# A change to a kernel

A Trainium2 kernel in raw Bass. Each change is traced through the code before it is run; then its result is given, and at the end why.

## The inputs

From the reference program:

~~~python
kernel_name = 'mk_gnn_resnorm_d2_gnn_r16_c739b2'
~~~

The reference program's inputs, by name, type and shape:

~~~text
x: float32 [6250, 256]
src: int32 [100000]
dst: int32 [100000]
edge_attr_64: float32 [100000, 64]
L0_gnn_W1: float32 [320, 256]
L0_gnn_b1: float32 [256]
L0_gnn_W2: float32 [256, 256]
L0_gnn_b2: float32 [256]
L0_gnn_Wg: float32 [320, 256]
L0_gnn_bg: float32 [256]
L0_gnn_gamma: float32 [256]
L0_gnn_beta: float32 [256]
L1_gnn_W: float32 [256, 256]
L1_gnn_b: float32 [256]
~~~

## The kernel

This version passes the check below. Parts that the changes do not touch are left out, as marked.

~~~python
import math
from contextlib import ExitStack
import numpy as np
import concourse.bass as bass
import concourse.mybir as mybir
P = 128
GROUP = 512
TILES = 4
STEP = 2 * TILES
HOP_SLOTS = 4
HOP_STEP = HOP_SLOTS * TILES
CHUNK = 7
P_SLOTS = 4
EPS = 1e-5
DENSE = 106
BLOCKS = 3
# ... lines 17 to 25 stand in the diff
BF16 = mybir.dt.bfloat16
I32 = mybir.dt.int32
ALU = mybir.AluOpType
ACT = mybir.ActivationFunctionType
AX = mybir.AxisListType
ds = bass.ds
def wait_count(engine, semaphore, count):
    if not isinstance(count, int) or count > 0:
        engine.wait_ge(semaphore, count)
def over_tiles(engine, step, first, last, turns, per=STEP):
# ... lines 36 to 42 left out
def ahead(i, u, lag, per=STEP):
    turn, place = i + (u + lag) // per, (u + lag) % per
    return turn, place, per * turn + place, per // TILES * turn + place // TILES
class Dense:
# ... lines 47 to 49 left out
        self.lower = [math.floor(self.scale * max(n - SLACK, 0) ** 2) - 1 for n in range(self.tiles + 1)]
        self.upper = [math.ceil(self.scale * (n + SLACK) ** 2) + 1 for n in range(self.tiles + 1)]
        self.span = BLOCKS * P
        self.first, self.last, self.start = [], [], [0]
# ... lines 54 to 57 left out
        self.entries = self.start[-1]
        self.blocks = BLOCKS * len(WIDTHS)
        self.steps = self.blocks * blocks
        self.per_block = blocks
    def entry(self, e):
        k = max(k for k in range(len(WIDTHS)) if self.start[k] <= e)
        return k, self.first[k] + e - self.start[k]
    def complete(self, m):
        k = m // BLOCKS
        return self.start[k] + max(n for n in range(self.first[k], self.last[k] + 1)
                                   if self.lower[n] < P * (m + 1)) - self.first[k]
    def touches(self, e):
        k, n = self.entry(e)
# ... lines 71 to 94 stand in the diff
def gnn_kernel(nc, x, src, dst, edge_attr, W1, b1, W2, b2, Wg, bg, gamma, beta, Wl, bl, out):
    N, H = x.shape
    E, DE = edge_attr.shape
    KC = H // P
    H2 = 2 * H
    NG = -(-E // GROUP)
    R = NG // 2
    HR = NG // HOP_SLOTS
    NT = NG * TILES
    OVERLAP = NG * GROUP - E
    NB = -(-N // P)
    NC = NB // CHUNK
    TAIL = N - (NB - 1) * P
    HD = H + 1
    HP = H + 2
# ... lines 110 to 114 left out
    plan = Dense(N, E, NB)
    ND, NE, NM = plan.tiles, plan.entries, plan.blocks
    DR = DENSE // 2
    SPARSE = NG - DENSE
    HALF = (NB + 1) // 2
    WIDEST = max(WIDTHS)
    PITCH = plan.span + WIDEST
    assert DENSE % 2 == 0 and 2 * HALF == NB + 1 and HALF * WIDEST <= 512 and (RUN + 1) * P < 2048
    entry_ends, step_ends = plan.turns(SPARSE)
# ... lines 124 to 128 left out
    counts_saved = nc.dram_tensor("counts_saved", (NM, P, NB, P), F16, kind="Internal").ap()
    with ExitStack() as ctx:
        def sb(name, shape, dt=F32):
            return ctx.enter_context(nc.sbuf_tensor(name, shape, dt))
# ... lines 133 to 139 stand in the diff
            return nc.alloc_sbuf_tensor_at(name, shape, dt, offset=arena_at + offset).ap()
        w_e_hi = at("w_e_hi", 0, [P, H2], F32R)
        w_e_lo = at("w_e_lo", 2048, [P, H2], F32R)
        w_2_hi = at("w_2_hi", 4096, [P, KC, H], F32R)
# ... lines 144 to 160 left out
        src_i, low_i, high_i = (scratch(n, k, I32) for k, n in enumerate(("src_i", "low_i", "high_i")))
        dst_c, high_c, min_c, span_c, dense_a = (scratch(n, k + 3) for k, n in enumerate(
            ("dst_c", "high_c", "min_c", "span_c", "dense_a")))
        dense_b, dense_v = (scratch(n, k) for k, n in enumerate(("dense_b", "dense_v")))
# ... lines 165 to 175 stand in the diff
        far_rows = at("far_rows", 115072, [P, TILES, H])
        logit_rows_t = at("logit_rows", 0, [P, 4, H])
        expo = at("expo", 4096, [P, 2, H])
        w_l_turned = at("w_l_turned", 6144, [P, KC, H])
# ... lines 180 to 189 left out
        wide = sb("wide", [P, (NB + 1) * WIDEST], F16)
        place_i = sb("place_i", [P, 1], I32)
        place = sb("place", [P, 1])
        place_f = sb("place_f", [P, 1])
        block_starts = sb("block_starts", [P, NB])
# ... lines 195 to 208 left out
        min_rows, span_rows = (setup_room[:, 512 * k:512 * k + 8 * DR].rearrange("p (j r) -> p j r", j=8)
                               for k in range(1, 3))
        base_rows, base_lo = (setup_room[:, 1536 + 2 * R * k:1536 + 2 * R * (k + 1)].rearrange(
# ... lines 212 to 223 stand in the diff
        code_base_i = code_base[:, :].bitcast(I32)
        first_row = sb("first_row", [P, NG])
        next_row = sb("next_row", [P, NG])
        agg = sb("agg", [P, NB + 1, HP])
        root = sb("root", [P, NB])
# ... lines 229 to 235 stand in the diff
        w_l = start_room[:, H2:H2 + KC * H].rearrange("p (k n) -> p k n", k=KC)
        w_2 = start_room[:, 2 * H2:3 * H2].rearrange("p (k n) -> p k n", k=KC)
        w_l_store = start_room[:, 3 * H2:3 * H2 + KC * H]
# ... lines 239 to 241 left out
        stats = spare[:, 0:84].rearrange("p (n t k) -> p n t k", n=2, k=6)
        moments = spare[:, 84:280].rearrange("p (n c t k) -> p n c t k", n=2, c=NC, k=2)
        scale = spare[:, 280:378].rearrange("p (n c t) -> p n c t", n=2, c=NC)
# ... lines 245 to 250 stand in the diff
        xa_turned xa_ready p_product p_ready core_opened
        ea_rounded ea_turned ea_ready hidden_product hidden_upper hidden_ready
        gate_product gate_added gate_ready core_seeded core_done msg_ready hot_ready scattered row_added agg_added
        slow_hot slow_scattered slow_added
# ... lines 255 to 261 stand in the diff
        S = {n: sem(n) for n in names}
        for c in range(NC):
            S[f"x_loaded{c}"] = sem(f"x_loaded{c}")
            S[f"x3_moved{c}"] = sem(f"x3_moved{c}")
        for k in range(2):
            for n in ("hot_ready scattered row_added agg_added slow_hot slow_scattered slow_added multiplied dense_half "
                      "dense_added part_upper part_rest part_middle part_ready").split():
                S[f"h{k}_{n}"] = sem(f"h{k}_{n}")
# ... lines 270 to 273 left out
        for j in range(BLOCKS):
            S[f"counts_kept{j}"] = sem(f"counts_kept{j}")
# ... lines 276 to 289 left out
        def at_group(stage, i, s, lag):
            turn, slot = i + (s + lag) // 2, (s + lag) % 2
# ... lines 292 to 296 left out
        def ea_pieces(s, odd, upper):
            first = DE * ((odd + (not upper)) % 2)
# ... lines 299 to 301 left out
        def column(table, t):
            return table[:, t:t + 1] if isinstance(t, int) else table[:, ds(t, 1)]
# ... lines 304 to 306 left out
        def chunk_pieces(c):
            first = CHUNK * c
            whole = CHUNK - (c == NC - 1)
            pieces = [(slice(P * first, P * (first + whole)), slice(0, P), slice(first, first + whole))]
# ... lines 311 to 317 left out
        def by_block(table, rows):
            count = rows.stop - rows.start
# ... lines 320 to 329 stand in the diff
                sp.dma_start(to, of).then_inc(S["rows_loaded"], 16)
            def load_x(c):
                for rows, parts_of, tiles in chunk_pieces(c):
                    sp.dma_start(agg[parts_of, tiles, 0:H], by_block(x, rows)).then_inc(S[f"x_loaded{c}"], 16)
# ... lines 334 to 368 left out
            for c in range(NC):
# ... lines 370 to 373 left out
                for rows, parts_of, tiles in chunk_pieces(c):
                    sp.dma_start(by_block(hop_table[0], rows), agg[parts_of, tiles, 0:H]).then_inc(S["hop_stored0"], 16)
# ... lines 376 to 411 left out
        def _(pool):
# ... lines 413 to 476 left out
        def _(pe):
# ... lines 478 to 526 left out
            def turn_w():
                pe.wait_ge(S["setup_loaded"], 16 * SETUP_LOADS)
                for o in range(KC):
                    for k in range(KC):
                        at = (k * KC + o) * P
# ... lines 532 to 562 left out
            def hidden_product(turn, s, g):
                pe.wait_ge(S["ea_ready"], 2 * (g + 1))
                pe.wait_ge(S[f"p_gathered{s}"], 16 * TILES * (turn + 1))
                for k in range(KC):
                    columns = slice(k * P, (k + 1) * P)
# ... lines 568 to 593 left out
            def scatter(rows_of, columns, ready, hop, turn, u, t, g):
# ... lines 595 to 598 left out
                if j == 0:
                    pe.wait_ge(S[hop + "hot_ready"], g + 1)
                    wait_count(pe, S[hop + "agg_added"], g)
                nc.tensor.matmul(banks[:, 6, 0:columns], hot[:, u % STEP, :], rows_of(u), start=j == 0,
                                 stop=j == TILES - 1).then_inc(S[hop + "scattered"], 1)
            def scatter_anywhere(rows_of, columns, ready, hop, turn, u, t, g):
# ... lines 605 to 610 left out
                pe.sem_inc(S["slow_begun"], 1)
# ... lines 612 to 620 left out
                for _ in range(TILES):
                    pe.sem_inc(S[hop + "scattered"], 1)
# ... lines 623 to 627 left out
            def edge_steps(scatter_stage):
                def step(i, s):
# ... lines 630 to 634 left out
                over_groups(pe, step, -3, NG)
            in_order = pe.value_load(fits[0:1, 0:1], min_val=0, max_val=1)
            with pe.If(in_order):
                edge_steps(scatter)
# ... lines 639 to 652 stand in the diff
                    pe.wait_ge(S["column_added"], plan.complete(m) + 1)
                if b == 0 and k == 1:
                    pe.wait_ge(S[f"counts_back{m % BLOCKS}"], 16 * (m // BLOCKS + 1))
                if b == 0:
                    wait_count(pe, S[f"h{k}_dense_added"], m - 1)
# ... lines 658 to 685 left out
            def gather_far(k, g):
                for j in range(TILES):
                    n = TILES * (DENSE * k + g) + j
                    pe.wait_ge(S["far_ready"], n + 1)
                    nc.tensor.matmul(banks[:, 5, 0:P], ones[:, :], hot[:, TILES, :], start=True, stop=True).then_inc(
                        S["far_spread"], 1)
                    def add_block(b, first, final):
# ... lines 693 to 699 stand in the diff
                    with pe.Fori(1, NB - 1) as b:
                        add_block(b, False, False)
                    add_block(NB - 1, False, True)
                pe.wait_ge(S["far_copied"], TILES * (DENSE * k + g) + TILES)
            def scatter_everywhere(k, g, rows_of):
                pe.sem_inc(S["slow_begun"], 1)
                with pe.Fori(0, NB) as w:
                    pe.wait_ge(S[f"h{k}_slow_hot"], g * NB + w + 1)
                    for j in range(TILES):
                        last = nc.tensor.matmul(banks[:, 6, 0:H], hot[:, j, :], rows_of(j), start=j == 0,
                                                stop=j == TILES - 1)
                    last.then_inc(S[f"h{k}_slow_scattered"], 1)
# ... lines 712 to 719 stand in the diff
                    gather_far(k, g)
                    scatter_everywhere(k, g, lambda j: far_rows[:, j, :])
                if k == 1:
                    pe.sem_inc(S["h1_multiplied"], NM)
                def scatter_near(i, n):
                    pe.wait_ge(S[f"h{k}_gathered{n}"], 16 * TILES * (i + 1))
                    scatter_everywhere(k, DENSE + HOP_SLOTS * i + n, lambda j: hop_rows[:, n, j, :])
                    for _ in range(TILES):
                        pe.sem_inc(S[f"h{k}_scattered"], 1)
# ... lines 729 to 752 left out
            pe.wait_ge(S["h1_dense_added"], NM)
# ... lines 754 to 760 left out
        def _(act):
            def load(to, of, done):
                act.dma_start(to, of).then_inc(S[done], 16)
# ... lines 764 to 783 left out
            def store_p(t):
                act.wait_ge(S["p_ready"], t + 1)
                count = P if t < NB - 1 else TAIL
# ... lines 787 to 808 left out
            def open_gate(turn, s, g):
                for half in range(2):
                    act.wait_ge(S["gate_added"], 2 * g + half + 1)
                    rows = gate[:, 2 * half:2 * half + 2, :]
                    nc.scalar.activation(rows, rows, ACT.Sigmoid).then_inc(S["gate_ready"], 1)
            def step(i, s):
# ... lines 815 to 821 left out
            act.wait_ge(S["agg_added"], NG)
            nc.scalar.activation(root[:, :], agg[:, 0:NB, H], ACT.Sqrt, bias=ones[:, 0:1]).then_inc(S["deg_rooted"], 1)
            def deviations(n, c):
                act.wait_ge(S["moments_ready"], CHUNK * (2 * c + n + 1))
                nc.scalar.activation(scale[:, n, c, :], moments[:, n, c, :, 1], ACT.Sqrt, bias=eps[:, :]).then_inc(
                    S["deviations_ready"], 1)
            def second_norm(c):
                act.wait_ge(S["shifts_ready"], c + 1)
                for j in range(CHUNK):
                    nc.scalar.activation(x3[:, CHUNK * c + j, :], node[:, c % 2, j, :], ACT.Identity,
                                         scale=scale[:, 1, c, j:j + 1], bias=shift[:, 1, c, j:j + 1]).then_inc(
                        S["x3_ready"], 1)
            def scale_g(c):
                act.wait_ge(S["dinv_made"], 1)
                act.wait_ge(S["x3_ready"], CHUNK * (c + 1))
                for t in range(CHUNK * c, CHUNK * (c + 1)):
                    nc.scalar.activation(agg[:, t, 0:H], x3[:, t, :], ACT.Copy, scale=dinv[:, t:t + 1]).then_inc(
                        S["g_ready"], 1)
            def upper_part(k, c):
                tiles = slice(CHUNK * c, CHUNK * (c + 1))
                if k == 0:
                    act.wait_ge(S["g_ready"], CHUNK * (c + 1))
                    for kept in range(NC):
                        if H3 * 2 * CHUNK * (c + 1) > X3_AT + H * 4 * CHUNK * kept:
                            act.wait_ge(S[f"x3_moved{kept}"], 16 * (chunk_copies(kept) + KEPT))
                else:
                    act.wait_ge(S["hop_scaled"], (CHUNK * (c + 1) + 1) // 2)
                    act.wait_ge(S["hop_scaled_act"], CHUNK * (c + 1) // 2)
                nc.scalar.copy(parts[:, tiles, 0:H], agg[:, tiles, 0:H]).then_inc(S[f"h{k}_part_upper"], 1)
            def middle_part(k, c):
                tiles = slice(CHUNK * c, CHUNK * (c + 1))
# ... lines 853 to 892 stand in the diff
                nc.scalar.activation(agg[:, t, 0:H], agg[:, t, 0:H], ACT.Copy, scale=dinv_square[:, t:t + 1]).then_inc(
                    S["hop_scaled_act"], 1)
            for c in range(NC + 1):
                if c < NC:
# ... lines 897 to 924 left out
        def _(dve):
            done = [0]
            def then(instruction):
                done[0] += 1
                instruction.then_inc(S["self_dve"], 1)
                dve.wait_ge(S["self_dve"], done[0])
# ... lines 931 to 954 left out
            for of, to in ((tile_min, min_rows), (tile_span, span_rows)):
                last = nc.vector.tensor_tensor(to[0:DR, :, :], ident[0:DR, 0:DR].unsqueeze(1).to_broadcast([DR, STEP, DR]),
                                               of[0:DR, :].unsqueeze(2).to_broadcast([DR, STEP, DR]), ALU.mult)
            last.then_inc(S["min_spread"], 1)
            def bias_p(t):
                dve.wait_ge(S["p_product"], t + 1)
                wait_count(dve, S[f"p_stored{t % P_SLOTS}"], 16 * (t // P_SLOTS))
                nc.vector.tensor_tensor(p_t[:, t % P_SLOTS, :], banks[:, 2 + t % 2, :], bias_in[:, :],
                                        ALU.add).then_inc(S["p_ready"], 1)
# ... lines 964 to 988 left out
            def code_segment(k):
# ... lines 990 to 992 left out
                base, code = code_base[:, ours], code_c[:, ours]
# ... lines 994 to 997 left out
                then(nc.vector.scalar_tensor_tensor(out=code, in0=high_c[:, tiles], scalar=float(WIDTHS[k]), in1=base,
                                                    op0=ALU.mult, op1=ALU.subtract))
                then(nc.vector.scalar_tensor_tensor(out=code, in0=code, scalar=1.0, in1=of_segment, op0=ALU.add, op1=ALU.add))
                then(nc.vector.scalar_tensor_tensor(out=code, in0=of_segment, scalar=0.0, in1=code, op0=ALU.is_ge,
                                                    op1=ALU.mult))
# ... lines 1003 to 1008 stand in the diff
                then(nc.vector.scalar_tensor_tensor(out=bad[:, n:m], in0=of, scalar=float(limit), in1=bad[:, n:m], op0=op,
                                                    op1=ALU.add))
            def check_positions():
                then(nc.vector.memset(bad, 0.0))
# ... lines 1013 to 1029 left out
            def check_steps():
                then(nc.vector.tensor_tensor(some[:, 0:ND - 1], least[:, 1:ND], least[:, 0:ND - 1], ALU.subtract))
                for k, width in enumerate(WIDTHS):
                    end = min(plan.last[k] + 1, ND - 1)
# ... lines 1034 to 1036 left out
            def decide():
# ... lines 1038 to 1041 left out
                nc.vector.tensor_copy(code_base_i, code_base[:, :]).then_inc(S["fits_known"], 1)
# ... lines 1043 to 1067 left out
            for t in range(NB):
# ... lines 1069 to 1085 left out
                    check_spans()
                if t == CHUNK + 13:
                    check_steps()
# ... lines 1089 to 1094 stand in the diff
                dve.wait_ge(S[f"p_stored{s}"], 16 * -(-(NB - s) // P_SLOTS))
            dve.wait_ge(S["p_product"], NB)
            dve.wait_ge(S["agg_cleared"], 4)
# ... lines 1098 to 1105 left out
            def lower_hidden(k):
                def stage(turn, s, g):
                    dve.wait_ge(S["hidden_upper"], 2 * g + k + 1)
                    nc.vector.scalar_tensor_tensor(out=hidden_lo[:, k, :], in0=banks[:, k, :], scalar=0.0,
                                                   in1=hidden_hi[:, k, :].bitcast(F32), op0=ALU.max,
                                                   op1=ALU.subtract).then_inc(S["hidden_ready"], 1)
                return stage
            def add_gate(turn, s, g):
                wait_count(dve, S["msg_ready"], 2 * g)
                for half in range(2):
                    dve.wait_ge(S["gate_product"], 2 * g + half + 1)
                    tiles = slice(2 * half, 2 * half + 2)
                    nc.vector.tensor_tensor(gate[:, tiles, :], banks[:, 2 + half, :].rearrange("p (j n) -> p j n", j=2),
                                            gathered[:, s, tiles, H:H2], ALU.add).then_inc(S["gate_added"], 1)
            def message(turn, s, g):
                wait_count(dve, S["scattered"], TILES * (g - 1))
                for half in range(2):
                    dve.wait_ge(S["core_done"], 2 * g + half + 1)
                    dve.wait_ge(S["gate_ready"], 2 * g + half + 1)
                    u = TILES * s + 2 * half
                    nc.vector.tensor_tensor(msg[:, u:u + 2, 0:H], banks[:, 4 + half, :].rearrange("p (j n) -> p j n", j=2),
                                            gate[:, 2 * half:2 * half + 2, :], ALU.mult).then_inc(S["msg_ready"], 1)
            def one_hot(hop, turn, u, t, g):
# ... lines 1129 to 1131 left out
                columns = lo_t[:, t:t + TILES] if isinstance(t, int) else lo_t[:, ds(t, TILES)]
                nc.vector.tensor_tensor(hot[:, u % STEP:u % STEP + TILES, :],
                                        iota[:, :].unsqueeze(1).to_broadcast([P, TILES, P]),
                                        columns.unsqueeze(2).to_broadcast([P, TILES, P]),
                                        ALU.is_equal).then_inc(S[hop + "hot_ready"], 1)
            def add_window(columns, hop, turn, u, t, g):
# ... lines 1138 to 1142 left out
                at = (base_row[0:1, s, pair_of:pair_of + 1] if isinstance(turn, int)
# ... lines 1144 to 1147 left out
                for later, takes, done in ((0, first_row, "row_added"), (1, next_row, "agg_added")):
                    where = block_of(agg, row + later, columns)
# ... lines 1150 to 1153 left out
            def add_anywhere(columns, hop, turn, u, t, g):
# ... lines 1155 to 1159 left out
                with dve.Fori(0, NB) as w:
# ... lines 1161 to 1167 left out
                    where = block_of(agg, w, columns)
# ... lines 1169 to 1171 left out
                dve.sem_inc(S[hop + "agg_added"], 1)
            def edge_steps(hot_stage, add_stage):
                def step(i, s):
# ... lines 1175 to 1185 left out
            with dve.Else():
                dve.sem_inc(S["slow_added"], 1)
# ... lines 1188 to 1190 left out
            nc.vector.tensor_tensor(dinv_square[:, :], dinv[:, :], dinv[:, :], ALU.mult).then_inc(S["dinv_made"], 1)
            def statistics(n, c):
                for j in range(CHUNK):
                    if n == 1:
                        dve.wait_ge(S["node_scaled"], 2 * CHUNK * c + CHUNK + j + 1)
                    rows = agg[:, CHUNK * c + j, 0:H] if n == 0 else node[:, c % 2, j, :]
                    nc.vector.bn_stats(stats[:, n, j, :], rows).then_inc(S["node_stats"], 1)
                for j in range(CHUNK):
                    dve.wait_ge(S["node_stats"], CHUNK * (2 * c + n) + j + 1)
                    nc.vector.bn_aggr(moments[:, n, c, j, :], stats[:, n, j, :]).then_inc(S["moments_ready"], 1)
            def reciprocals(n, c):
                dve.wait_ge(S["deviations_ready"], 2 * c + n + 1)
                then(nc.vector.reciprocal(scale[:, n, c, :], scale[:, n, c, :]))
            def first_norm(c):
                dve.wait_ge(S["moments_ready"], CHUNK * (2 * c + 1))
                wait_count(dve, S["h0_part_ready"], c - 1)
                for j in range(CHUNK):
                    nc.vector.scalar_tensor_tensor(out=node[:, c % 2, j, :], in0=agg[:, CHUNK * c + j, 0:H],
                                                   scalar=moments[:, 0, c, j, 0:1], in1=gamma_all, op0=ALU.subtract,
                                                   op1=ALU.mult).then_inc(S["node_scaled"], 1)
                dve.wait_ge(S["beta_added"], c + 1)
                for j in range(CHUNK):
                    dve.wait_ge(S["node_scaled"], 2 * CHUNK * c + j + 1)
                    nc.vector.scalar_tensor_tensor(out=node[:, c % 2, j, :], in0=node[:, c % 2, j, :],
                                                   scalar=scale[:, 0, c, j:j + 1], in1=x3[:, CHUNK * c + j, :], op0=ALU.mult,
                                                   op1=ALU.add).then_inc(S["node_scaled"], 1)
            def less_mean(c):
# ... lines 1218 to 1242 stand in the diff
                if k:
                    dve.wait_ge(S["h0_multiplied"], BLOCKS * (k - 1) + plan.touches(e) + 1)
                    for j in range(plan.touches(e) + 1):
                        dve.wait_ge(S[f"counts_kept{j}"], 16 * k)
# ... lines 1247 to 1268 stand in the diff
                                        lo_t[:, t:t + TILES].unsqueeze(2).to_broadcast([P, TILES, P]),
                                        ALU.is_equal).then_inc(S[f"h{k}_hot_ready"], 1)
            def add_hop(k, turn):
# ... lines 1272 to 1277 left out
                for later, takes, done_of in ((0, first_row, "row_added"), (1, next_row, "agg_added")):
                    where = block_of(agg, row + later, H)
                    nc.vector.scalar_tensor_tensor(out=where, in0=banks[:, 6 + turn % 2, 0:H], scalar=takes[:, g:g + 1],
                                                   in1=where, op0=ALU.mult, op1=ALU.add).then_inc(S[f"h{k}_{done_of}"], 1)
# ... lines 1282 to 1303 stand in the diff
                        if place_in == PLACES // 2:
                            add_hop(k, turn - 1)
# ... lines 1306 to 1314 left out
            def gather_far(k, g):
                far = hot[:, TILES, :]
                for j in range(TILES):
# ... lines 1318 to 1320 left out
                    nc.vector.tensor_scalar(far, ident[:, :], -1.0, None, ALU.mult).then_inc(S["far_signed"], 1)
                    dve.wait_ge(S["far_signed"], 3 * n + 1)
                    nc.vector.tensor_copy(place_f[:, :], column(src_t, TILES * g + j)).then_inc(S["far_signed"], 1)
                    dve.wait_ge(S["far_signed"], 3 * n + 2)
                    nc.vector.tensor_scalar(far, far, place_f[:, 0:1], None, ALU.mult).then_inc(S["far_ready"], 1)
                    dve.sem_inc(S["far_signed"], 1)
                    dve.wait_ge(S["far_spread"], n + 1)
# ... lines 1328 to 1334 stand in the diff
                    nc.vector.tensor_copy(far_rows[:, j, :], banks[:, 4, 0:H]).then_inc(S["far_copied"], 1)
                dve.wait_ge(S["far_copied"], TILES * (DENSE * k + g) + TILES)
            def add_everywhere(k, g):
                hop_of = f"h{k}_"
                dve.sem_inc(S["slow_begun"], 1)
                with dve.Fori(0, NB) as w:
# ... lines 1341 to 1346 left out
                    where = block_of(agg, w, H)
                    nc.vector.tensor_tensor(where, where, banks[:, 6, 0:H], ALU.add).then_inc(S[hop_of + "slow_added"], 1)
                dve.wait_ge(S[hop_of + "slow_added"], (g + 1) * NB + 1)
            def hop_anywhere(k):
# ... lines 1351 to 1358 stand in the diff
                with dve.Fori(DENSE, NG) as g:
                    add_everywhere(k, g)
                    dve.sem_inc(S[f"h{k}_agg_added"], 1)
                dve.sem_inc(S[f"h{k}_dense_added"], NM)
            dve.wait_ge(S["hop_stored0"], 16 * all_copies)
            dve.wait_ge(S["h0_part_ready"], NC)
            for k in range(2):
# ... lines 1366 to 1369 left out
                if k == 0:
                    dve.wait_ge(S["h0_agg_added"], SPARSE)
                    dve.wait_ge(S["h0_dense_added"], NM)
                    for t in range(0, NB, 2):
                        nc.vector.tensor_scalar(agg[:, t, 0:H], agg[:, t, 0:H], dinv_square[:, t:t + 1], None,
                                                ALU.mult).then_inc(S["hop_scaled"], 1)
                    for j in range(BLOCKS):
                        dve.wait_ge(S[f"counts_kept{j}"], 16 * (NM // BLOCKS))
                    for c in range(NC):
# ... lines 1379 to 1381 left out
                        nc.vector.tensor_tensor(rows, agg[:, tiles, 0:H], parts[:, tiles, 0:H], ALU.subtract).then_inc(
                            S["h1_part_rest"], 1)
                        dve.wait_ge(S["h1_part_middle"], c + 1)
                        nc.vector.tensor_tensor(parts[:, tiles, H2:H3], rows, parts[:, tiles, H:H2], ALU.subtract).then_inc(
                            S["h1_part_ready"], 1)
                    dve.wait_ge(S["hop_stored1"], 16 * all_copies)
            def logit_rows(t):
                dve.wait_ge(S["logits_done"], t + 1)
                wait_count(dve, S["expd"], t - 3)
                nc.vector.scalar_tensor_tensor(out=logit_rows_t[:, t % 4, :], in0=banks[:, 2 + t % 2, 0:H],
                                               scalar=dinv[:, t:t + 1], in1=bias_l, op0=ALU.mult,
                                               op1=ALU.add).then_inc(S["logit_rows"], 1)
# ... lines 1394 to 1397 left out
            def add_logits(t):
# ... lines 1399 to 1401 left out
                nc.vector.tensor_tensor(x3[:, t, :], x3[:, t, :], logit_rows_t[:, t % 4, :], ALU.add).then_inc(
# ... lines 1403 to 1433 left out
def kernel(**inputs):
# ... lines 1435 to 1438 left out
    for name in _INS:
        a = np.ascontiguousarray(inputs[name])
        arrays[f"in_{name}"] = a
        args.append(nc.dram_tensor(f"in_{name}", a.shape, mybir.dt.from_np(a.dtype), kind="ExternalInput").ap())
# ... lines 1443 to 1446 left out
~~~

## The check

Each version is built for the chip and then run in the instruction-level simulator with its race detector on. The run must end, and the outputs must be finite and agree with the reference within bounds. A version can fail by a data race, a semaphore race, a deadlock, NaN or inf, wrong values, a read of memory that it has not written, or a refusal by the build. The simulator fills memory that was never written with NaN and refuses most reads of bytes that still belong to an earlier tile.

## Change 1, to the kernel above

~~~diff
--- before.py
+++ after.py
@@ -17,9 +17,12 @@
 WIDTHS = (7, 9, 10, 12, 13)
 SLACK = 6
 RUN = 13
-CODES = 3
-STRIPS = 4
+CODES = 5
+FIRST_CODES = 4
+COLUMN_LAG = 3
+STRIPS = 6
 PLACES = 8
+PIECES, BUILDS, MOST_BUILDS = 13, 5, 8
 F32 = mybir.dt.float32
 F32R = mybir.dt.float32r
 F16 = mybir.dt.float16
@@ -71,24 +74,40 @@
         return min((self.upper[n] + WIDTHS[k] - self.span * k) // P, BLOCKS - 1)
     def free_after(self, e):
         k = self.entry(e)[0]
-        if not k:
-            return 0
-        if k == len(WIDTHS) - 1 and self.touches(e):
-            return BLOCKS * k
-        return BLOCKS * (k - 1) + self.touches(e) + 1
+        return BLOCKS * (k - 1) + self.touches(e) + 1 if k else 0
+    def early(self):
+        return self.complete(0) + 1
+    def banks_of(self, e):
+        wide = WIDTHS[self.entry(e)[0]] * (self.per_block + 1) > 512
+        return [2 * (e % 2), 2 * (e % 2) + 1] if wide else [e % 4]
+    def last_in_banks(self, e):
+        return max([f for f in range(max(0, e - 6), e) if set(self.banks_of(f)) & set(self.banks_of(e))], default=-1)
+    def slot(self, e):
+        early = self.early()
+        return e % FIRST_CODES if e < early else (e - early) % CODES
+    def last_in_slot(self, e):
+        early = self.early()
+        if e < early:
+            return e - FIRST_CODES
+        return e - CODES if e - CODES >= early else early - 1
     def turns(self, groups):
-        entry_ends, step_ends, entry, step = [0], [0], 0, 0
+        entry, step = self.early(), 0
+        entry_ends, step_ends = [entry], [step]
+        def build(most):
+            count = 0
+            while count < most and entry + count < self.entries and \
+                    self.free_after(entry + count) * self.per_block <= step_ends[-1]:
+                count += 1
+            return count
         for _ in range(groups):
-            can = sum(self.per_block for m in range(self.blocks) if self.complete(m) < entry)
-            now = min(10, can - step)
-            until = min(self.entries, entry + (6 if now >= 5 else 9))
-            while entry < until and self.free_after(entry) * self.per_block <= step:
-                entry += 1
+            can = sum(self.per_block for m in range(self.blocks) if self.complete(m) < entry) - step
+            first = build(BUILDS)
+            now = min(PIECES - first, can)
+            entry += max(first, build(min(MOST_BUILDS, PIECES - now)))
             step += now
             entry_ends.append(entry)
             step_ends.append(step)
-        step_ends[-1] = self.steps
-        assert entry == self.entries
+        assert entry == self.entries and step == self.steps
         return entry_ends, step_ends
 def share(first, last, part, parts):
     return range(first + (last - first) * part // parts, first + (last - first) * (part + 1) // parts)
@@ -133,7 +152,7 @@
         def sem(name):
             return ctx.enter_context(nc.semaphore(name))
         banks = ctx.enter_context(nc.psum_tensor("banks", [P, 8, 512], F32))
-        ARENA = 120064
+        ARENA = 127296
         arena_at = (nc.sbuf_base + 31) // 32 * 32
         sb("arena", [P, (arena_at - nc.sbuf_base + ARENA) // 4 + 1])
         def at(name, offset, shape, dt=F32):
@@ -165,11 +184,19 @@
         assert SCRATCH_AT + 8 * ROW <= 115072
         parts = at("parts", 0, [P, NB, H3], BF16)
         counts = at("counts", 75264, [P, NB + 1, PITCH], F16)
-        halves = counts.rearrange("p (b h) c -> p b h c", b=2)
         ring = at("ring", 75264, [P, BLOCKS, NB, P], F16)
         rest = at("rest", 100352, [P, 2, CHUNK * H])
-        codes = at("codes", 115072, [P, CODES, (NB + 1) * WIDEST], F16)
-        low_hot = at("low_hot", 119296, [P, CODES, P], F16)
+        hot = at("hot", 120064, [P, STEP, P])
+        dst_t = at("dst_t", 124160, [P, NT])
+        codes_at = [(115072 + 1312 * n, 119296 + 256 * n) for n in range(3)] + [
+            (124160 + 1568 * n, 124160 + 1568 * n + 1312) for n in range(2)]
+        codes = [at(f"codes{n}", where, [P, (NB + 1) * WIDEST], F16) for n, (where, _) in enumerate(codes_at)]
+        low_hot = [at(f"low_hot{n}", where, [P, P], F16) for n, (_, where) in enumerate(codes_at)]
+        FIRST_COLUMNS = (NB + 1) * WIDTHS[0]
+        first_codes = [at(f"first_codes{n}", 120064 + 1024 * n, [P, FIRST_COLUMNS], F16) for n in range(FIRST_CODES)]
+        first_low = [at(f"first_low{n}", 120064 + 1024 * n + 704, [P, P], F16) for n in range(FIRST_CODES)]
+        assert 2 * FIRST_COLUMNS <= 704 and 2 * (NB + 1) * WIDEST == 1300 and len(codes_at) == CODES
+        assert 2 * 1568 <= 4 * NT and plan.entry(plan.early())[0] == 0
         assert NB * H3 * 2 == 75264 and 75264 + (NB + 1) * PITCH * 2 <= 115072
         gamma_all = at("gamma_all", 115072, [P, H])
         beta_all = at("beta_all", 116096, [P, H])
@@ -212,12 +239,12 @@
             "p (s r) -> p s r", s=2) for k in range(2))
         base_i, base_lo_i = (setup_room[:, 2048 + 256 * k:2048 + 256 * k + 2 * R].bitcast(I32).rearrange(
             "p (s r) -> p s r", s=2) for k in range(2))
-        strips = sb("strips", [P, STRIPS, 2, HALF], F16)
+        strips = sb("strips", [P, STRIPS, NB + 1], F16)
+        covered = sb("covered", [P, 2])
         base_row = sb("base_row", [1, 2, R], I32)
         fits = sb("fits", [1, 1], I32)
         src_t = sb("src_t", [P, NT], I32)
         lo_t = sb("lo_t", [P, NT], BF16)
-        dst_t = sb("dst_t", [P, NT])
         low_c = sb("low_c", [P, ND])
         code_c = sb("code_c", [P, NE])
         code_base = sb("code_base", [P, NE])
@@ -229,7 +256,6 @@
         dinv = sb("dinv", [P, NB])
         dinv_square = sb("dinv_square", [P, NB])
         eps = sb("eps", [P, 1])
-        hot = sb("hot", [P, STEP, P])
         gathered = sb("gathered", [P, 2, TILES, H2])
         start_room = gathered[:, :, :, :].rearrange("p s j n -> p (s j n)")
         w_e = start_room[:, 0:H2]
@@ -245,6 +271,7 @@
         shift = spare[:, 378:476].rearrange("p (n c t) -> p n c t", n=2, c=NC)
         w_x = room[:, 0:KC * H2].rearrange("p (k n) -> p k n", k=KC)
         msg = room.rearrange("p (u n) -> p u n", u=STEP)
+        EARLY = plan.early()
         names = """rows_loaded wx_loaded setup_loaded consts_ready iota_made agg_cleared rows_made tables_turned
         tables_copied w_turned w_copied w_split base_spread base_turned fits_known pool_masked self_dve
         dense_turned dense_copied min_spread min_turned beta_added
@@ -255,7 +282,7 @@
         deg_rooted dinv_made node_stats moments_ready deviations_ready shifts_ready node_scaled
         x3_ready g_ready w_l_stored final_loaded
         slow_begun hop_scaled hop_scaled_act
-        codes_ready column_cleared built strip_ready evac_done column_added tail_cleared
+        codes_ready column_cleared built strip_ready evac_done column_added
         far_signed far_free far_ready far_spread far_hot far_gathered far_copied
         h_turned h_ready logits_done logit_rows logit_top expd y_added y_stats y_moments lse_ready
         y_deviation y_shift y_ready_act y_ready_dve y_stored""".split()
@@ -320,10 +347,20 @@
             return (table[rows, :].rearrange("(t p) n -> p t n", p=P) if count % P == 0
                     else table[rows, :].rearrange("(t p) n -> p t n", t=1))
         all_copies = sum(chunk_copies(c) for c in range(NC))
-        def clears_tail(e):
-            k, n = plan.entry(e)
-            return k == len(WIDTHS) - 1 and plan.touches(e) >= 1 and (
-                n == plan.first[k] or plan.touches(e - 1) < 1)
+        def codes_of(e):
+            k = plan.entry(e)[0]
+            columns = (NB + 1) * WIDTHS[k]
+            n = plan.slot(e)
+            return (first_codes[n], first_low[n], columns) if e < EARLY else (codes[n], low_hot[n], columns)
+        def product_of(e):
+            width, of = WIDTHS[plan.entry(e)[0]], plan.banks_of(e)
+            if len(of) == 1:
+                return banks[:, of[0], 0:(NB + 1) * width].rearrange("p (b w) -> p b w", w=width)
+            return banks[:, of[0]:of[0] + 2, 0:HALF * width].rearrange("p b (h w) -> p b h w", w=width)
+        def in_blocks_of(e, table, first, width):
+            if len(plan.banks_of(e)) == 1:
+                return table[:, :, ds(first, width)]
+            return table.rearrange("p (b h) c -> p b h c", b=2)[:, :, :, ds(first, width)]
         @block.sync
         def _(sp):
             def load_rows(to, of):
@@ -639,14 +676,19 @@
             with pe.Else():
                 edge_steps(scatter_anywhere)
             def build(e):
-                k = plan.entry(e)[0]
-                columns = HALF * WIDTHS[k]
+                code, low, columns = codes_of(e)
+                of = plan.banks_of(e)
+                each = columns // len(of)
                 pe.wait_ge(S["codes_ready"], e + 1)
-                wait_count(pe, S["evac_done"], e - 1)
-                for half in range(2):
-                    last = nc.tensor.matmul(banks[:, 2 * (e % 2) + half, 0:columns], low_hot[:, e % CODES, :],
-                                            codes[:, e % CODES, columns * half:columns * (half + 1)], start=True, stop=True)
+                wait_count(pe, S["evac_done"], plan.last_in_banks(e) + 1)
+                for n, bank in enumerate(of):
+                    last = nc.tensor.matmul(banks[:, bank, 0:each], low[:, :], code[:, each * n:each * (n + 1)], start=True,
+                                            stop=True)
                 last.then_inc(S["built"], 1)
+            pe.wait_ge(S["hidden_ready"], KC * NG)
+            pe.wait_ge(S["gate_added"], 2 * NG)
+            for e in range(EARLY):
+                build(e)
             def multiply(k, m, b):
                 if b == 0 and k == 0:
                     pe.wait_ge(S["evac_done"], plan.complete(m) + 1)
@@ -693,7 +735,7 @@
                         pe.wait_ge(S["far_hot"], NB * n + b + 1)
                         for at_part in range(3):
                             rows = block_of(parts, b, H3)[:, H * at_part:H * (at_part + 1)]
-                            last = nc.tensor.matmul(banks[:, 4, 0:H], low_hot[:, 0, :], rows, start=first and at_part == 0,
+                            last = nc.tensor.matmul(banks[:, 4, 0:H], low_hot[0][:, :], rows, start=first and at_part == 0,
                                                     stop=final and at_part == 2, skip_group_check=True)
                         last.then_inc(S["far_gathered"], 1)
                     add_block(0, True, False)
@@ -712,8 +754,7 @@
                 pe.wait_ge(S[f"h{k}_slow_added"], (g + 1) * NB + 1)
             def hop_anywhere(k):
                 if k == 0:
-                    pe.wait_ge(S["tail_cleared"], 1)
-                    pe.sem_inc(S["built"], NE)
+                    pe.sem_inc(S["built"], NE - EARLY)
                     pe.sem_inc(S["h0_multiplied"], NM)
                 pe.wait_ge(S[f"h{k}_part_ready"], NC)
                 with pe.Fori(0, DENSE) as g:
@@ -853,40 +894,54 @@
                 act.wait_ge(S[f"h{k}_part_rest"], c + 1)
                 rows = node[:, c % 2, :, :] if k == 0 else rest[:, c % 2, :].rearrange("p (t n) -> p t n", n=H)
                 nc.scalar.copy(parts[:, tiles, H:H2], rows).then_inc(S[f"h{k}_part_middle"], 1)
-            deviations(0, 0)
-            for c in range(NC):
-                deviations(1, c)
-                if c + 1 < NC:
-                    deviations(0, c + 1)
-                if c >= 1:
-                    middle_part(0, c - 1)
-                second_norm(c)
-                scale_g(c)
-                upper_part(0, c)
-            middle_part(0, NC - 1)
+            coming = []
             def load_base(e):
-                return act.value_load(code_base_i[0:1, e:e + 1], min_val=0, max_val=plan.span)
-            def evacuate(e, first):
+                coming.append(act.value_load(code_base_i[0:1, e:e + 1], min_val=0, max_val=plan.span))
+            def evacuate(e):
+                if e + 1 < NE:
+                    load_base(e + 1)
                 k = plan.entry(e)[0]
                 width = WIDTHS[k]
-                by_column = banks[:, 2 * (e % 2):2 * (e % 2) + 2, 0:HALF * width].rearrange("p b (h w) -> p b h w", w=width)
+                by_column = product_of(e)
                 act.wait_ge(S["built"], e + 1)
                 wait_count(act, S["column_added"], e - STRIPS + 1)
-                nc.scalar.copy(strips[:, e % STRIPS, :, :], by_column[:, :, :, 0]).then_inc(S["strip_ready"], 1)
+                strip = strips[:, e % STRIPS, :]
+                if len(plan.banks_of(e)) == 1:
+                    nc.scalar.copy(strip, by_column[:, :, 0]).then_inc(S["strip_ready"], 1)
+                else:
+                    nc.scalar.copy(strip.rearrange("p (b h) -> p b h", b=2), by_column[:, :, :, 0]).then_inc(
+                        S["strip_ready"], 1)
                 wait_count(act, S["evac_done"], e)
                 if k:
                     act.wait_ge(S["h0_multiplied"], BLOCKS * (k - 1) + plan.touches(e) + 1)
                     for j in range(plan.touches(e) + 1):
                         act.wait_ge(S[f"counts_kept{j}"], 16 * k)
-                if clears_tail(e):
-                    act.wait_ge(S["tail_cleared"], 1)
-                nc.scalar.copy(halves[:, :, :, ds(first + 1, width - 1)], by_column[:, :, :, 1:width]).then_inc(
+                rest_of_columns = by_column[:, :, 1:width] if len(plan.banks_of(e)) == 1 else by_column[:, :, :, 1:width]
+                nc.scalar.copy(in_blocks_of(e, counts, coming.pop(0) + 1, width - 1), rest_of_columns).then_inc(
                     S["evac_done"], 1)
-            first = load_base(0)
-            for e in range(NE):
-                coming = load_base(e + 1) if e + 1 < NE else None
-                evacuate(e, first)
-                first = coming
+            pieces = 5 * NC
+            def evacuate_some(piece):
+                for e in share(0, EARLY, piece, pieces):
+                    evacuate(e)
+            load_base(0)
+            deviations(0, 0)
+            for c in range(NC):
+                evacuate_some(5 * c)
+                deviations(1, c)
+                evacuate_some(5 * c + 1)
+                if c + 1 < NC:
+                    deviations(0, c + 1)
+                if c >= 1:
+                    middle_part(0, c - 1)
+                evacuate_some(5 * c + 2)
+                second_norm(c)
+                evacuate_some(5 * c + 3)
+                scale_g(c)
+                evacuate_some(5 * c + 4)
+                upper_part(0, c)
+            middle_part(0, NC - 1)
+            for e in range(EARLY, NE):
+                evacuate(e)
             act.wait_ge(S["h0_agg_added"], SPARSE)
             act.wait_ge(S["h0_dense_added"], NM)
             for t in range(1, NB, 2):
@@ -1003,6 +1058,11 @@
                 then(nc.vector.scalar_tensor_tensor(out=code, in0=of_segment, scalar=top, in1=code, op0=ALU.is_lt,
                                                     op1=ALU.mult))
                 then(nc.vector.tensor_single_scalar(code, code, -1.0, ALU.add))
+            def mark_covered():
+                for n in range(2):
+                    then(nc.vector.tensor_scalar(covered[:, n:n + 1], place[:, 0:1], float(P * (NM - 2 + n) - WIDTHS[-1]), None,
+                                                 ALU.add))
+                    then(nc.vector.tensor_tensor(covered[:, n:n + 1], covered[:, n:n + 1], min_c[:, ND - 1:ND], ALU.is_lt))
             bad, some = dense_v[0:1, :], dense_b[0:1, :]
             least, spans = min_c[0:1, :], span_c[0:1, :]
             def accuse(n, m, of, limit, op):
@@ -1089,6 +1149,7 @@
                 if CHUNK + 15 <= t < CHUNK + 15 + 2 * len(WIDTHS) and (t - CHUNK) % 2:
                     code_segment((t - CHUNK - 15) // 2)
                 if t == CHUNK + 15 + 2 * len(WIDTHS):
+                    mark_covered()
                     decide()
                 bias_p(t)
             for s in range(P_SLOTS):
@@ -1218,25 +1279,16 @@
                 nc.vector.scalar_tensor_tensor(out=shift[:, 1, c, :], in0=moments[:, 1, c, :, 0], scalar=-1.0,
                                                in1=scale[:, 1, c, :], op0=ALU.mult, op1=ALU.mult).then_inc(
                     S["shifts_ready"], 1)
-            statistics(0, 0)
-            for c in range(NC):
-                reciprocals(0, c)
-                first_norm(c)
-                statistics(1, c)
-                if c + 1 < NC:
-                    statistics(0, c + 1)
-                reciprocals(1, c)
-                less_mean(c)
             first_of = {}
-            def make_codes(e):
-                if e >= NE:
+            def make_codes(e, end):
+                if e >= end:
                     return
                 first_of[e] = dve.value_load(code_base_i[0:1, e:e + 1], min_val=0, max_val=plan.span)
-                k, n = plan.entry(e)
-                columns = 2 * HALF * WIDTHS[k]
-                wait_count(dve, S["built"], e - CODES + 1)
-                nc.vector.tensor_scalar(low_hot[:, e % CODES, :], wide[:, 0:P], low_c[:, n:n + 1], None, ALU.is_equal)
-                nc.vector.tensor_scalar(codes[:, e % CODES, 0:columns], wide[:, 0:columns], code_c[:, e:e + 1], None,
+                n = plan.entry(e)[1]
+                code, low, columns = codes_of(e)
+                wait_count(dve, S["built"], plan.last_in_slot(e) + 1)
+                nc.vector.tensor_scalar(low[:, :], wide[:, 0:P], low_c[:, n:n + 1], None, ALU.is_equal)
+                nc.vector.tensor_scalar(code[:, 0:columns], wide[:, 0:columns], code_c[:, e:e + 1], None,
                                         ALU.is_equal).then_inc(S["codes_ready"], 1)
             def add_column(e):
                 k, n = plan.entry(e)
@@ -1247,22 +1299,42 @@
                 if n == plan.first[k]:
                     nc.vector.memset(counts[:, :, 0:1], 0.0).then_inc(S["column_cleared"], 1)
                     dve.wait_ge(S["column_cleared"], k + 1)
-                if clears_tail(e):
-                    dve.wait_ge(S["h0_multiplied"], BLOCKS * k)
-                    for j in range(BLOCKS):
-                        dve.wait_ge(S[f"counts_kept{j}"], 16 * k)
-                    wait_count(dve, S["evac_done"], e)
-                    nc.vector.memset(counts[:, :, plan.lower[ND - 1] - plan.span * k:plan.span], 0.0).then_inc(
-                        S["tail_cleared"], 1)
                 dve.wait_ge(S["strip_ready"], e + 1)
                 wait_count(dve, S["evac_done"], e)
                 wait_count(dve, S["column_added"], e)
-                where = halves[:, :, :, ds(first_of.pop(e), 1)].rearrange("p b h c -> p b (h c)")
-                nc.vector.tensor_tensor(where, where, strips[:, e % STRIPS, :, :], ALU.add).then_inc(S["column_added"], 1)
+                where = counts[:, :, ds(first_of.pop(e), 1)].rearrange("p b c -> p (b c)")
+                nc.vector.tensor_tensor(where, where, strips[:, e % STRIPS, :], ALU.add).then_inc(S["column_added"], 1)
+            pieces = 5 * NC
+            def build_some(piece):
+                for e in share(0, EARLY, piece, pieces):
+                    make_codes(e + FIRST_CODES - 1, EARLY)
+                    if e >= COLUMN_LAG:
+                        add_column(e - COLUMN_LAG)
+            dve.wait_ge(S["agg_added"], NG)
+            for e in range(FIRST_CODES - 1):
+                make_codes(e, EARLY)
+            statistics(0, 0)
+            for c in range(NC):
+                reciprocals(0, c)
+                build_some(5 * c)
+                first_norm(c)
+                build_some(5 * c + 1)
+                statistics(1, c)
+                build_some(5 * c + 2)
+                if c + 1 < NC:
+                    statistics(0, c + 1)
+                build_some(5 * c + 3)
+                reciprocals(1, c)
+                less_mean(c)
+                build_some(5 * c + 4)
+            for e in range(EARLY - COLUMN_LAG, EARLY):
+                add_column(e)
             def hot_hop(k, turn):
                 if turn >= SPARSE:
                     return
                 t = TILES * (DENSE + turn)
+                if turn == 0 and k == 0:
+                    dve.wait_ge(S["built"], EARLY)
                 wait_count(dve, S[f"h{k}_scattered"], TILES * (turn - 1))
                 nc.vector.tensor_tensor(hot[:, turn % 2 * TILES:(turn % 2 + 1) * TILES, :],
                                         iota[:, :].unsqueeze(1).to_broadcast([P, TILES, P]),
@@ -1282,22 +1354,27 @@
             def add_dense(k, m):
                 dve.wait_ge(S[f"h{k}_multiplied"], m + 1)
                 dve.wait_ge(S[f"h{k}_agg_added"], max(1, agg_seen[0]))
-                nc.vector.tensor_tensor(agg[:, m, 0:H], agg[:, m, 0:H], banks[:, 4 + m % 2, 0:H], ALU.add).then_inc(
-                    S[f"h{k}_dense_half"], 1)
-                dve.wait_ge(S[f"h{k}_dense_half"], m + 1)
-                nc.vector.tensor_tensor(agg[:, m, 0:H], agg[:, m, 0:H], banks[:, 4 + m % 2, H:H2], ALU.add).then_inc(
-                    S[f"h{k}_dense_added"], 1)
+                for half, done in ((0, "dense_half"), (1, "dense_added")):
+                    rows, product = agg[:, m, 0:H], banks[:, 4 + m % 2, H * half:H * (half + 1)]
+                    if half:
+                        dve.wait_ge(S[f"h{k}_dense_half"], m + 1)
+                    if m < NM - 2:
+                        last = nc.vector.tensor_tensor(rows, rows, product, ALU.add)
+                    else:
+                        last = nc.vector.scalar_tensor_tensor(out=rows, in0=product, scalar=covered[:, m - NM + 2:m - NM + 3],
+                                                              in1=rows, op0=ALU.mult, op1=ALU.add)
+                    last.then_inc(S[f"h{k}_{done}"], 1)
             def hop(k):
                 ends = late_ends if k else step_ends
                 hot_hop(k, 0)
                 if k == 0:
-                    for e in range(CODES - 1):
-                        make_codes(e)
+                    for e in range(EARLY, EARLY + CODES - 1):
+                        make_codes(e, NE)
                 for turn in range(SPARSE):
                     for place_in in range(PLACES):
                         if k == 0:
                             for e in share(entry_ends[turn], entry_ends[turn + 1], place_in, PLACES):
-                                make_codes(e + CODES - 1)
+                                make_codes(e + CODES - 1, NE)
                                 add_column(e)
                         if place_in == 1:
                             hot_hop(k, turn + 1)
@@ -1328,7 +1405,7 @@
                     dve.sem_inc(S["slow_begun"], 1)
                     with dve.Fori(0, NB) as b:
                         dve.wait_ge(S["far_free"], NB * n + b + 1)
-                        nc.vector.tensor_scalar(low_hot[:, 0, :], banks[:, 5, 0:P], place[:, 0:1], column(block_starts, b),
+                        nc.vector.tensor_scalar(low_hot[0][:, :], banks[:, 5, 0:P], place[:, 0:1], column(block_starts, b),
                                                 ALU.add, ALU.is_equal).then_inc(S["far_hot"], 1)
                         dve.wait_ge(S["far_gathered"], NB * n + b + 1)
                         dve.sem_inc(S["far_free"], 1)
@@ -1351,8 +1428,7 @@
                 dve.sem_inc(S[f"h{k}_slow_added"], 1)
                 if k == 0:
                     dve.sem_inc(S["far_free"], 1)
-                    dve.sem_inc(S["column_added"], NE)
-                    nc.vector.memset(counts, 0.0).then_inc(S["tail_cleared"], 1)
+                    dve.sem_inc(S["column_added"], NE - EARLY)
                 with dve.Fori(0, DENSE) as g:
                     gather_far(k, g)
                     add_everywhere(k, g)
~~~

### Trace

1. The diff, hunk by hunk.
 - Constants: CODES 3 to 5, FIRST_CODES 4, COLUMN_LAG 3, STRIPS 4 to 6, BUILDS 5, PIECES 13, MOST_BUILDS 8.
 - Dense: `early`, `banks_of`, `last_in_banks`, `slot`, `last_in_slot`; `turns` starts at `early()` and asserts exact ends.
 - ARENA 120064 to 127296; `hot` at 120064, `dst_t` at 124160; `codes` and `low_hot` become lists; `first_codes`/`first_low` overlay `hot`; two code slots overlay `dst_t`; `halves` goes.
 - `strips` reshaped to NB+1; `covered` is new; the old `dst_t` and `hot` allocations go; `tail_cleared` goes.
 - PE: early builds after the edge phase; the `hop_anywhere` count becomes NE - EARLY.
 - ACT: early evacuations are interleaved with the norms; base loads are queued in `coming`.
 - DVE: `mark_covered`; early codes and columns between norms; `add_dense` masks the last two blocks; `hot_hop` waits for `built`.

2. Space. ARENA grows 127296 - 120064 = 7232 bytes. The removed `hot` is 8*128*4 = 4096 bytes. `dst_t` is 4*NT, and the assert asks 4*NT >= 3136; 127296 - 124160 = 3136 would give NT = 784, NG = 196. Then 4096 + 3136 = 7232: neutral. Strips: NB = 49 (75264/(49*768) = 2, with H = 128), so before 4*2*25*2 = 400 bytes, now 6*50*2 = 600. Growth is about 208 bytes with `covered`; nearly neutral.

3. Code slots. 50*13*2 = 1300 bytes, slot pitch 1312, low hot 256, so each of the two slots over `dst_t` ends at 1568. Three old slots: 115072 + 3*1312 = 119008 <= 119296; 119296 + 768 = 120064, exactly where `hot` starts. First slots: 50*7*2 = 700 <= 704, 704 + 256 = 960 <= 1024; four fill 4096. No overlap among them.

4. Who else uses 115072..120064? `far_rows`, `gamma_all`, `beta_all` overlay it. `gamma_all` is read by `first_norm`. The early codes use only the 120064 area, and `codes[...]` is first written in `hop(0)`, after all `first_norm`. The wait before that on the gpsimd beta reads existed earlier through `beta_added`, which `first_norm` waits for. Closed.

5. `hot` early overlay: the DVE writes `first_codes` while PE could still read `hot` for the last scatter. DVE waits `agg_added >= NG`; that add follows `scattered`, so the scatter's last matmul is done. In the slow branch `hot` is consumed before `slow_scattered`. Closed. PE reads `first_codes` after `codes_ready >= e+1`; low and code are both DVE writes, with only the second incrementing; DVE is strict FIFO and the earlier code had the same pair, completion being in order.

6. `hot_hop(0,0)` writes `hot[:,0:4]` after `built >= EARLY`. This is emitted before `make_codes(EARLY..)`. In the fallback, `hop_anywhere` writes hot after `sem_inc built`? DVE `add_column(EARLY-1)` waits `strip_ready >= EARLY`, itself behind `built`; so PE reads of first slots are complete and known to DVE through that chain. Closed.

7. `dst_t` readers: perhaps the slow paths: `add_anywhere`/`add_everywhere` (lines 1155-1167, 1341-1346, left out). `add_everywhere` compares destinations, presumably with `dst_t`, in the hop fallback. In fallback are late codes written? `make_codes(e, NE)` for e >= EARLY is in `hop`, the in-order branch, so `dst_t` stays whole there. In the in-order branch lines 1129-1131 show `lo_t` for hot. Closed on printed lines.

8. PSUM. Early builds use banks 0..3, one each, when width*50 <= 512: 7 -> 350, 9 -> 450, 10 -> 500 single; 12 -> 600, 13 -> 650 wide, halves 300 and 325. Banks 0,1 were hidden products, 2,3 gate products. PE waits `hidden_ready >= KC*NG` and `gate_added >= 2*NG`. `hidden_ready` is incremented by `lower_hidden(k)` once per k and g; KC = H/P = 1, while `lower_hidden` runs over k with hidden_hi [P,k,:]. `hidden_product` loops `for k in range(KC)` too, and waits `hidden_upper >= 2*g+k+1`, which makes two per group. So KC is 2?

9. Resolve: H2 = 2H and `banks[:,2+half,:]` split j=2 over 512 gives n = 256 = H. So H = 256, KC = 2, and H3*2*NB = 75264 with H3 = 768 gives NB = 49. This agrees with step 2. hidden_ready total is 2*NG. Closed. Readers of banks 0,1 include ACT `hidden_upper`, which precedes DVE `hidden_ready`. Banks 2,3 closed by `gate_added`.

10. Bank reuse: `last_in_banks` takes the largest earlier f within 6 sharing a bank. e=4: shares with 0, wait `evac_done >= 1`. At a single to wide change, e even wide uses 0,1, singles e-4 (bank 0) and e-3 (bank 1) when e%4=0: max e-3. For e%4=2 wide uses 0,1; e-2 has bank 0, e-1 bank 1: wait e, serial but live. `evac_done` is serial through `wait_count(act, evac_done, e)`, so a count of f+1 covers all earlier. The strip copy precedes the rest copy on ACT; FIFO. Window 6 covers a period of 4. Closed. DVE touches no build bank in that phase; dense uses 4,5 and scatter 6,7.

11. Deadlock of the early part. DVE: codes 0..2 first, then `build_some(piece)` for each e makes code e+3 and adds column e-3. Code e+3 waits `built >= last_in_slot+1 = e+3-4+1 = e`. PE build e-1 waits `evac_done >= e-1-4+1 = e-4`. ACT evac e-5 precedes in ACT piece p' <= the DVE piece; all ACT work for earlier e is in the same or earlier pieces. DVE piece 5c runs after reciprocals(0,c), which needs `deviations(0,c)`, placed before ACT's piece 5c. ACT piece 5c e needs built e+1, i.e. code e, issued 3 ahead in DVE, whose predecessors are before. Column add e-3 needs strip e-2, evac e-3. ACT strip e waits `column_added >= e-5`: DVE adds e-6 in the trip for e-3, no later than the same piece. Closed within pieces.

12. Cross-norm order. DVE piece 5c+3 comes before reciprocals(1,c), which waits `deviations(1,c)`, issued on ACT after piece 5c; ACT piece 5c evac needs DVE codes of piece 5c, before. `deviations(1,c)` needs `statistics(1,c)` on DVE, before piece 5c+2. ACT's 5c+1 piece follows. DVE trip in piece 5c+2 needing evac up to e-3 needs ACT past deviations(1,c), satisfied by statistics(1,c), ahead. DVE 5c+3 requires ACT past `deviations(0,c+1)` and `middle_part(0,c-1)`: the former's statistics precede 5c+3; ACT piece 5c+2 follows `middle_part`, needing `part_rest`, from pool. Pool's rest for c-1 needs upper part c-1 on ACT, earlier. DVE 5c+4 needs ACT piece 5c+3 after `second_norm(c)`, needing `shifts_ready` from less_mean(c), before 5c+4. But DVE 5c+4 columns up to e-3 may need only earlier pieces. ACT 5c+4 follows scale_g(c), needing `dinv_made` and x3_ready. `first_norm` waits `h0_part_ready >= c-1`, needing middle_part c-2 on ACT, in iteration c-1 before piece 5c-3. Live.

13. `counts` at 75264 early: what held those bytes? `gathered` is separate; x3 at X3_AT and edge buffers lie in the arena. DVE `add_column(0)` memsets `counts[:,:,0:1]`, and ACT copies into counts during the norms. `rest` at 100352 is inside counts' span but is used only for k=1; for k=0 `node` serves. `upper_part` waits on `x3_moved` where parts overtake X3_AT: `H3*2*CHUNK*(c+1) > X3_AT + ...`. The largest left side is 768*2*49 = 75264, so X3_AT is below 75264, possibly with x3 of 49*1024 = 50176 bytes. 1536*49 past X3_AT + 1024*49 fits x3 ending by 75264. The exact placement lines are left out; the printed lines show no norm operand inside counts.

14. `counts` writers are ordered after the edge phase: ACT's first copy needs `built`, which needs DVE codes, which follow `agg_added >= NG`; all message reads are done. First-column read: `add_column(0)` reads column `first` after the memset of column 0, and later entries read columns filled by an earlier entry, in `evac_done` order.

15. Tail masking. The removed memset cleared columns beyond the last tile. Now those columns keep segment k=3's counts, which are finite, so 0*product is 0, not NaN. `covered` for row p of block NM-2+n is P*(NM-2+n)+p-13 < min of the last tile: row < min+13, exactly the last width. NM = 15, so blocks 13 and 14. The old clear applied only from `touches >= 1`, that is block 13 upward. Matches. `covered` is written with `then` waits, and the copies into `place` and `min_c` stand before later `then` waits; `scalar_tensor_tensor` takes one PSUM input.

16. Late slots: for e = EARLY..EARLY+4 `last_in_slot` = EARLY-1, so `built >= EARLY`, no stall. `turns` admits an entry only when `free_after*NB` steps were done at the turn's start, and steps only for completed blocks; the asserts guard the end. `entry_ends` starts at EARLY, so add_column EARLY follows. Old `strips` lag 6 is covered by `column_added`.

17. Forecast: no fault follows from the printed lines. The riskiest access is the early write into `hot`'s bytes and into `counts` during the norms; `dve.wait_ge(S["agg_added"], NG)` and `dve.wait_ge(S["built"], EARLY)` close the first on both sides. What remains is unseen placement around `counts`. A pass is expected.

Verdict before the run: it passes the check (chance of passing: 77 in 100).

### Result

The version deadlocked.

~~~text
DeadlockException: Deadlock detected!
simulate(): machine quiescent with 20 timeline(s) still parked — deadlock:
  core 0 I-14590: parked on SemWait { wait: SyncWait { sync_type: semaphore, id: 149, ant_name: Some("moments_ready"), wait_mode: sem_ge_imm, wait_value: Some(21), wait_reg: None }, receive_overhead_ns: 8 }
  core 0 I-184: parked on SemWait { wait: SyncWait { sync_type: semaphore, id: 153, ant_name: Some("x3_ready"), wait_mode: sem_ge_imm, wait_value: Some(7), wait_reg: None }, receive_overhead_ns: 0 }
  core 0 I-27103: parked on SemWait { wait: SyncWait { sync_type: semaphore, id: 163, ant_name: Some("strip_ready"), wait_mode: sem_ge_imm, wait_value: Some(7), wait_reg: None }, receive_overhead_ns: 11 }
  core 0 I-2962: parked on SemWait { wait: SyncWait { sync_type: semaphore, id: 212, ant_name: Some("h0_part_upper"), wait_mode: sem_ge_imm, wait_value: Some(1), wait_reg: None }, receive_overhead_ns: 35 }
[cut]
~~~

## Trying a fix

The printed part of the message parks ACT on `moments_ready` 21, which is `deviations(0, 1)`, and DVE on `strip_ready` 7, which is `add_column(6)`. ACT has passed pieces 0 and 1 only. DVE is in trip e = 9 of piece 2, ahead of `statistics(0, 1)`, so each waits for the other. These positions require `2 * EARLY // 35` = 6 and `3 * EARLY // 35` >= 10, so EARLY is 117 to 122 and pieces hold three or four entries. `COLUMN_LAG = 3` makes a fourth trip need its own piece's first strip. Pieces 5c+1 (before `statistics(1, c)`) and 5c+3 (before `less_mean(c)`) have the same cycle. A repair must let every DVE piece need earlier ACT pieces only; a lag of four does so everywhere, where moving one piece cures one place.

~~~diff
--- before.py
+++ after.py
@@ -20,5 +20,5 @@
 CODES = 5
 FIRST_CODES = 4
-COLUMN_LAG = 3
+COLUMN_LAG = 4
 STRIPS = 6
 PLACES = 8
~~~

With at most four trips in a piece, column e - 4 always belongs to an earlier piece. Strip e on ACT needs column e - 6, added in trip e - 2 of the same or an earlier DVE piece, so six strips suffice. Codes stay three ahead and need evacuation e - 5 at most. One more loaded base stays live on DVE. The larger risk is a second fault hidden by the deadlock: a left-out placement under `counts` or `dst_t`, or the late turns. Chance of passing: 70 in 100.

The patched version passed the check.

The run confirms that a lag of four ends the deadlock, and the race detector found nothing; it was not run on a chip. The patch cures the fault and keeps the interleaving, for one more column in flight. "Pieces 5c+1 [...] and 5c+3 [...] have the same cycle" is too wide: only such pieces with four entries do, and pieces 1 and 3 hold three for `EARLY` 117 to 122. "A repair must let every DVE piece need earlier ACT pieces only" is too strict as well: on the printed lines, nothing that ACT waits for ahead of its pieces 5c and 5c+4 stands behind the DVE piece of the same number, so those may need their own piece. The lag suffices while no piece exceeds four entries, which no printed assert checks.

## Why change 1 failed

The deciding rule comes from the code: each engine meets its waits in program order, so a piece may wait for the other engine's piece of the same number only if nothing ahead of that piece waits for work behind the waiting one. Before the change no strip copy or column add stood among the norms: ACT and DVE each issued theirs after its own norm loop. A chip running these waits would hang too.

The trace in hindsight. Steps 11 and 12 went wrong. Step 11 ended "Closed within pieces", treating a need for ACT's same piece as harmless. Step 12 then said that piece 5c+2 "needs ACT past deviations(1,c)". In the printed ACT loop `evacuate_some(5 * c + 2)` also follows `deviations(0, c + 1)`, whose statistics DVE issues only after `build_some(5 * c + 2)`.

A lag of 3 avoids the same piece only if no piece exceeds three entries; the size of `share(0, EARLY, piece, pieces)` was never counted. With 35 pieces, any `EARLY` above 105 gives a piece of four or more.

The same test fails for a piece 5c+1 or 5c+3 of four entries; step 12 missed both. Step 2's "H = 128" was also false; step 9 put it at 256. Step 7 closed the slow path on printed lines, although the lines that decide it are left out, and lines 1129 to 1131, which it cites for `lo_t`, are not printed either. Step 8 gave the wait on `hidden_upper` to `hidden_product`; the printed one stands in `lower_hidden`.

To carry over. When work is split into numbered pieces interleaved with another handshake on two engines, compare the lag with the largest piece, then check for each piece whether the consumer's wait precedes the producer of a wait standing before that same piece on the other engine.
